# A change to a kernel

A Trainium2 kernel in Tile. Each change is traced through the code before it is run; then its result is given, and at the end why.

## The inputs

From the reference program:

~~~python
kernel_name = 'mk_adaln_d1_jaxref_r4_1ace7e'
~~~

The reference program's inputs, by name, type and shape:

~~~text
L0_attn_hidden_states: float32 [4, 512, 1024]
L0_attn_in_proj_w: float32 [1024, 4096]
L0_attn_conv_w: float32 [2048, 4]
L0_attn_conv_b: float32 [2048]
L0_attn_x_proj_w: float32 [96, 2048]
L0_attn_dt_proj_w: float32 [2048, 64]
L0_attn_dt_bias: float32 [2048]
L0_attn_A_log: float32 [2048, 16]
L0_attn_D_param: float32 [2048]
L0_attn_out_proj_w: float32 [1024, 2048]
L0_attn_dt_ln_w: float32 [64]
L0_attn_B_ln_w: float32 [16]
L0_attn_C_ln_w: float32 [16]
L0_ffn_W_res: float32 [16, 1024]
L0_ffn_W_pre: float32 [4, 1024]
L0_ffn_W_post: float32 [4, 1024]
L0_ffn_H_res_base: float32 [4, 4]
L0_ffn_H_pre_base: float32 [4]
L0_ffn_H_post_base: float32 [4]
L0_ffn_gate: float32 [1]
L0_ffn_W_branch: float32 [256, 256]
L0_c: float32 [4, 1024]
L0_wmod: float32 [1024, 6144]
~~~

## The kernel

This version passes the check below. Parts that the changes do not touch are left out, as marked.

~~~python
from contextlib import ExitStack
import concourse.bass as bass
import concourse.tile as tile
from concourse import mybir
from concourse.masks import make_identity
from concourse._compat import with_exitstack
F32 = mybir.dt.float32
AF = mybir.ActivationFunctionType
ALU = mybir.AluOpType
AX = mybir.AxisListType
PSUM = bass.MemoryType.PSUM
DRAM = bass.MemoryType.DRAM
P = 128
B, T, H = 4, 512, 1024
DIN, N, R, KC = 2048, 16, 64, 4
TB = 256
NH = T // TB
NBLK = B * NH
TT = TB // P
# ... lines 20 to 27 stand in the diff
NTT = B * T // P
SINKHORN_ITERS = 50
INV_TAU = 10.0
EPS_RMS = 1e-06
EPS_LN = 1e-05
EPS_FFN = 1.1920929e-07
SA, CA, GA, SB, CB, GB = range(6)
@with_exitstack
def adaln_block(
    ctx: ExitStack,
    tc: tile.TileContext,
    x: bass.AP,
    c_t: bass.AP,
    wmod: bass.AP,
    in_w: bass.AP,
    out_w: bass.AP,
    xproj_w: bass.AP,
    dtproj_w: bass.AP,
    conv_w: bass.AP,
    conv_b: bass.AP,
    dt_bias: bass.AP,
    d_param: bass.AP,
    a_log: bass.AP,
    ln_w: bass.AP,
    w24: bass.AP,
    base24: bass.AP,
    gate: bass.AP,
    w_branch: bass.AP,
    out: bass.AP,
):
# ... lines 58 to 64 stand in the diff
    make_identity(nc, ident)
    nhalf = const.tile([P, 8], F32, name="nhalf")
    pool.memset(nhalf, -0.5)
    mod_t = const.tile([P, 6, HC, B], F32, name="mod_t")
    x1_dram = [dram.tile([TB, H], F32, name=f"x1_{k}", tag=f"x1_{k}") for k in range(NBLK)]
    def rsqrt(dst, src):
        pool.tensor_tensor(dst, src, nhalf[:, : src.shape[1]], ALU.pow)
    def layernorm_stats(pl, xt, n, name):
        st = pl.tile([P, n, 2, 6], F32, name=f"st_{name}", tag="ln_st")
        mv = pl.tile([P, n, 2], F32, name=f"mv_{name}", tag="ln_mv")
        ve = pl.tile([P, n], F32, name=f"ve_{name}", tag="ln_ve")
        for t in range(n):
            for s in range(2):
                vec.bn_stats(st[:, t, s, :], xt[:, t, s * 512 : (s + 1) * 512])
            vec.bn_aggr(mv[:, t, :], st[:, t, :, :])
        vec.tensor_scalar(ve, mv[:, :, 1], EPS_LN, None, ALU.add)
        rs = pl.tile([P, n], F32, name=f"rs_{name}", tag="ln_rs")
        rsqrt(rs, ve)
        return mv, rs
# ... lines 84 to 93 stand in the diff
        load(ct, c_t)
        sc = p1.tile([P, HC, B], F32, name="sc")
        act.activation(sc, ct, AF.Exp, scale=-1.0)
        vec.tensor_scalar(sc, sc, 1.0, None, ALU.add)
# ... lines 98 to 104 stand in the diff
                for j in range(2):
                    for k in range(HC):
                        pe.matmul(
                            pm[:, 2 * q + j, :],
                            w[:, k, j * P : (j + 1) * P],
                            sc[:, k, :],
                            start=(k == 0),
                            stop=(k == HC - 1),
                        )
            m = mod_t[:, kind]
            if kind in (CA, CB):
                vec.tensor_scalar(m, pm, 1.0, None, ALU.add)
            elif kind in (GA, GB):
                sg = p1.tile([P, HC, B], F32, name=f"sg_{kind}", tag="sg")
                vec.tensor_copy(m, pm)
                vec.tensor_scalar(sg, m, 0.0, 2.0, ALU.is_ge, ALU.mult)
                ab = p1.tile([P, HC, B], F32, name=f"ab_{kind}", tag="ab")
                vec.tensor_scalar(ab, m, -1.0, 0.25, ALU.mult, ALU.max)
                vec.tensor_tensor(ab, ab, m, ALU.max)
                vec.scalar_tensor_tensor(m, sg, -1.0, ab, ALU.add, ALU.mult)
            else:
                vec.tensor_copy(m, pm)
        xpw = p1.tile([P, DC, E], F32, name="xpw")
        dtw = p1.tile([R, DIN], F32, name="dtw")
        cw = p1.tile([P, DC, KC], F32, name="cw")
        cb = p1.tile([P, DC], F32, name="cb")
        dtb = p1.tile([P, DC], F32, name="dtb")
# ... lines 132 to 139 stand in the diff
            load(xpw, xproj_w)
            load(lnw, ln_w.partition_broadcast(P))
            load(dtw, dtproj_w)
            load(dtb, dt_bias)
            load(dpar, d_param)
# ... lines 145 to 239 stand in the diff
            rs = p1.tile([P, TT, 3], F32, name=f"rs_{k}", tag="rs")
            vec.tensor_reduce(rs[:, :, 0:1], sq[:, :, :R], AX.X, ALU.add)
            vec.tensor_reduce(
                rs[:, :, 1:3], sq[:, :, R:].rearrange("p t (s n) -> p t s n", n=N), AX.X, ALU.add
            )
            vec.tensor_scalar(rs[:, :, 0:1], rs[:, :, 0:1], 1.0 / R, EPS_RMS, ALU.mult, ALU.add)
            vec.tensor_scalar(rs[:, :, 1:3], rs[:, :, 1:3], 1.0 / N, EPS_RMS, ALU.mult, ALU.add)
            rr = p1.tile([P, TT, 3], F32, name=f"rr_{k}", tag="rr")
            rsqrt(rr.rearrange("p t s -> p (t s)"), rs.rearrange("p t s -> p (t s)"))
            vec.tensor_tensor(
                ss[:, :, :R], ss[:, :, :R], rr[:, :, 0:1].to_broadcast([P, TT, R]), ALU.mult
            )
            for s in range(2):
                seg = ss[:, :, R + s * N : R + (s + 1) * N]
                vec.tensor_tensor(
# ... lines 255 to 394 stand in the diff
        ps_bc = ph.enter_context(tc.tile_pool(name="ps_bc", bufs=2, space=PSUM))
        ps_tr = ph.enter_context(tc.tile_pool(name="ps_ft", bufs=4, space=PSUM))
        ps_lg = ph.enter_context(tc.tile_pool(name="ps_lg", bufs=2, space=PSUM))
        w24_sb = p1.tile([P, HC, NL], F32, name="w24_sb")
        load(w24_sb, w24)
        base = p1.tile([P, NL], F32, name="base")
        load(base, base24.partition_broadcast(P))
        wbr = p1.tile([P, C // P, C], F32, name="wbr")
        load(wbr, w_branch)
        gt = p1.tile([P, 1], F32, name="gt")
        load(gt, gate.partition_broadcast(P))
        gm = p1.tile([P, 1], F32, name="gm")
        act.activation(gt, gt, AF.Exp, scale=-1.0)
        vec.tensor_scalar(gt, gt, 1.0, None, ALU.add)
        vec.reciprocal(gt, gt)
        vec.tensor_scalar(gm, gt, -1.0, 1.0, ALU.mult, ALU.add)
        ones = p1.tile([P, P], F32, name="ones")
        pool.memset(ones, 1.0)
        x1 = p1.tile([P, NTT, H], F32, name="x1")
        h2 = p1.tile([P, NTT, H], F32, name="h2")
        lg = p1.tile([P, NTT, NL], F32, name="lg")
        rows = {}
        def mod_rows(b, kind):
            t = p1.tile([P, H], F32, name=f"row_{b}_{kind}", tag=f"row_{kind}")
            rows[b, kind] = t
            for q in range(2):
                pb = ps_bc.tile([P, 4, P], F32, name=f"pb_{b}_{kind}_{q}", tag="bc")
                for i in range(4):
                    dg = p2.tile([P, P], F32, name=f"dg_{b}_{kind}_{q}_{i}", tag="dg")
                    vec.tensor_scalar(
                        dg, ident, mod_t[:, kind, 4 * q + i, b : b + 1], None, ALU.mult
                    )
                    pe.matmul(pb[:, i, :], ones, dg, start=True, stop=True)
                act.copy(t[:, q * 512 : (q + 1) * 512], pb.rearrange("p i c -> p (i c)"))
        def front(i):
            b, r = divmod(i, T // P)
            src = x1_dram[i // TT]
            load(x1[:, i, :], src[(i % TT) * P : (i % TT + 1) * P, :])
            mv, rs = layernorm_stats(p2, x1[:, i : i + 1, :], 1, f"f{i}")
            hh = h2[:, i, :]
            vec.tensor_scalar(hh, x1[:, i, :], mv[:, 0, 0:1], rs, ALU.subtract, ALU.mult)
            vec.tensor_tensor(hh, hh, rows[b, CB], ALU.mult)
            pool.tensor_tensor(hh, hh, rows[b, SB], ALU.add)
            junk = p1.tile([P, H], F32, name=f"junk_{i}", tag="junk")
            ms = p2.tile([P, 1], F32, name=f"ms_{i}", tag="ms")
            act.activation(junk, hh, AF.Square, accum_out=ms)
            vec.tensor_scalar(ms, ms, 1.0 / H, EPS_FFN, ALU.mult, ALU.add)
            r2 = p2.tile([P, 1], F32, name=f"r2_{i}", tag="r2")
            rsqrt(r2, ms)
            ht = p2.tile([P, HC, P], F32, name=f"hft_{i}", tag="hft")
            for q in range(2):
                pt = ps_tr.tile([P, 4, P], F32, name=f"pft_{i}_{q}", tag="tr")
                for j in range(4):
                    h0 = (4 * q + j) * P
                    pe.transpose(pt[:, j, :], hh[:, h0 : h0 + P], ident)
                act.copy(ht[:, 4 * q : 4 * q + 4, :], pt)
            pl = ps_lg.tile([P, NL], F32, name=f"plg_{i}", tag="lg")
            for j in range(HC):
                pe.matmul(pl, ht[:, j, :], w24_sb[:, j, :], start=(j == 0), stop=(j == HC - 1))
            vec.scalar_tensor_tensor(lg[:, i, :], pl, r2, base, ALU.mult, ALU.add)
        HT = NTT // 2
        hres = p1.tile([P, NTT, NS, NS], F32, name="hres")
        hpp = p1.tile([P, NTT, 2, NS], F32, name="hpp")
        def sinkhorn(hf):
            ts_ = slice(hf * HT, (hf + 1) * HT)
            sh = [P, HT, NS, NS]
            def small(name):
                return p1.tile([P, HT, NS], F32, name=f"{name}_{hf}")
            z = p1.tile(sh, F32, name=f"z_{hf}")
            w = p1.tile(sh, F32, name=f"zw_{hf}")
            nu, nv, mx, sm = small("nu"), small("nv"), small("mx"), small("sm")
            vec.tensor_scalar(
                z, lg[:, ts_, : NS * NS].rearrange("p t (i j) -> p t i j", j=NS), INV_TAU, None,
                ALU.mult,
            )
            pool.memset(nv, 0.0)
            def over_i(v):
                return v.unsqueeze(2).to_broadcast(sh)
            def over_j(v):
                return v.unsqueeze(3).to_broadcast(sh)
            def half_step(new, old, along_old, along_new, view):
                vec.tensor_tensor(w, z, along_old(old), ALU.subtract)
                vec.tensor_reduce(mx, view(w), AX.X, ALU.max)
                vec.tensor_tensor(w, w, along_new(mx), ALU.subtract)
                act.activation(w, w, AF.Exp)
                vec.tensor_reduce(sm, view(w), AX.X, ALU.add)
                act.activation(sm, sm, AF.Ln)
                vec.tensor_tensor(new, mx, sm, ALU.add)
                yield
            for _ in range(SINKHORN_ITERS):
                yield from half_step(nu, nv, over_i, over_j, lambda a: a)
                yield from half_step(
# ... lines 487 to 489 left out
            vec.tensor_tensor(w, z, over_j(nu), ALU.subtract)
            vec.tensor_tensor(w, w, over_i(nv), ALU.subtract)
            act.activation(w, w, AF.Exp)
            vec.tensor_scalar(hr, w, gt, None, ALU.mult)
            dg = hr.rearrange("p t i j -> p t (i j)")[:, :, 0 : NS * NS : NS + 1]
            vec.tensor_scalar(dg, dg, gm, None, ALU.add)
        def softmaxes(hf):
            ts_ = slice(hf * HT, (hf + 1) * HT)
# ... lines 498 to 500 left out
            src = lg[:, ts_, NS * NS :].rearrange("p t (s n) -> p t s n", n=NS)
            vec.tensor_reduce(s, src, AX.X, ALU.max)
            vec.tensor_tensor(v, src, s.unsqueeze(3).to_broadcast(sh), ALU.subtract)
            act.activation(v, v, AF.Exp)
            vec.tensor_reduce(s, v, AX.X, ALU.add)
            vec.reciprocal(s, s)
            vec.tensor_tensor(v, v, s.unsqueeze(3).to_broadcast(sh), ALU.mult)
        ybr = {}
        def branch(i):
            hs = [h2[:, i, n * C : (n + 1) * C] for n in range(NS)]
            xp = p2.tile([P, C], F32, name=f"xpre_{i}", tag="xpre")
            act.activation(xp, hs[0], AF.Copy, scale=hpp[:, i, 0, 0:1])
            for n in range(1, NS):
                vec.scalar_tensor_tensor(xp, hs[n], hpp[:, i, 0, n : n + 1], xp, ALU.mult, ALU.add)
            pt = ps_tr.tile([P, C // P, P], F32, name=f"pxt_{i}", tag="tr")
            for j in range(C // P):
                pe.transpose(pt[:, j, :], xp[:, j * P : (j + 1) * P], ident)
            xt = p2.tile([P, C // P, P], F32, name=f"xpt_{i}", tag="xpt")
            act.copy(xt, pt)
            py = ps_tr.tile([P, C], F32, name=f"pyb_{i}", tag="tr")
            for j in range(C // P):
                pe.matmul(py, xt[:, j, :], wbr[:, j, :], start=(j == 0), stop=(j == C // P - 1))
            yb = p1.tile([P, C], F32, name=f"yb_{i}", tag="yb", bufs=HT)
            act.copy(yb, py)
            ybr[i] = yb
        def mix(i):
            b = i // (T // P)
            hs = [h2[:, i, n * C : (n + 1) * C] for n in range(NS)]
            o = p2.tile([P, NS, C], F32, name=f"o_{i}", tag="o")
            for n in range(NS):
                act.activation(o[:, n, :], ybr[i], AF.Copy, scale=hpp[:, i, 1, n : n + 1])
                for m in range(NS):
                    vec.scalar_tensor_tensor(
                        o[:, n, :], hs[m], hres[:, i, n, m : m + 1], o[:, n, :], ALU.mult, ALU.add
                    )
            of = o.rearrange("p n c -> p (n c)")
            pool.tensor_tensor(of, of, rows[b, GB], ALU.mult)
            vec.tensor_tensor(of, of, x1[:, i, :], ALU.add)
            r = i % (T // P)
            load(out[b, r * P : (r + 1) * P, :], of)
        for hf in range(2):
            for i in range(hf * HT, (hf + 1) * HT):
                if i % (T // P) == 0:
                    for kind in (CB, SB):
                        mod_rows(i // (T // P), kind)
# ... lines 546 to 548 left out
        while runs:
            for g in list(runs):
                if next(g, runs) is runs:
                    runs.remove(g)
        for i in range(NTT):
            if i % (T // P) == 0:
                mod_rows(i // (T // P), GB)
            branch(i)
            mix(i)
def kernel(**inputs):
# ... lines 559 to 566 left out
    arrays = {
        "x": at["hidden_states"],
        "c_t": chunks(a["L0_c"].T),
        "wmod": a["L0_wmod"].reshape(HC, P, 6 * H // TB, TB).transpose(2, 1, 0, 3),
        "in_w": at["in_proj_w"].reshape(HC, P, 2 * NP, TB).transpose(2, 1, 0, 3),
        "out_w": at["out_proj_w"].reshape(HC, P, DC, P).transpose(0, 3, 2, 1),
# ... lines 573 to 589 left out
    args = [
        nc.dram_tensor(k, v.shape, mybir.dt.from_np(v.dtype), kind="ExternalInput").ap()
        for k, v in arrays.items()
    ]
    args.append(nc.dram_tensor("out_dram", (B, T, H), F32, kind="ExternalOutput").ap())
# ... lines 595 to 598 left out
~~~

## The check

Each version is built for the chip and then run in the instruction-level simulator with its race detector on. The run must end, and the outputs must be finite and agree with the reference within bounds. A version can fail by a data race, a semaphore race, a deadlock, NaN or inf, wrong values, a read of memory that it has not written, or a refusal by the build. The simulator fills memory that was never written with NaN and refuses most reads of bytes that still belong to an earlier tile. Tile gives a tile its slot at its first write; tiles of one tag take their slots in the order in which the code first writes them, while other ready work may be reordered; a deadlock over slots is found when the kernel is built.

## Change 1, to the kernel above

~~~diff
--- before.py
+++ after.py
@@ -20,8 +20,10 @@
 HC = H // P
 DC = DIN // P
 NP = DC // 2
-G = 4
-NG = N // G
+PAD = KC - 1
+QC = 4
+NQ = DC // QC
+GB_ = 4
 E = R + 2 * N
 NS, C = 4, 256
 NL = NS * NS + 2 * NS
@@ -58,7 +60,7 @@
     nc = tc.nc
     vec, act, pool, pe = nc.vector, nc.scalar, nc.gpsimd, nc.tensor
     load = nc.sync.dma_start
-    act.preload_act_table_set("natural_log_exp_and_others")
+    act.preload_act_table_set("exp_and_others")
     const = ctx.enter_context(tc.tile_pool(name="const", bufs=1))
     dram = ctx.enter_context(tc.tile_pool(name="dram", bufs=1, space=DRAM))
     ident = const.tile([P, P], F32, name="ident")
@@ -84,10 +86,9 @@
     with ExitStack() as ph:
         p1 = ph.enter_context(tc.tile_pool(name="p1", bufs=1))
         p2 = ph.enter_context(tc.tile_pool(name="p2", bufs=2))
-        ps_mm = ph.enter_context(tc.tile_pool(name="ps_mm", bufs=3, space=PSUM))
-        ps_da = ph.enter_context(tc.tile_pool(name="ps_da", bufs=3, space=PSUM))
-        ps_y = ph.enter_context(tc.tile_pool(name="ps_y", bufs=1, space=PSUM))
-        ps_tr = ph.enter_context(tc.tile_pool(name="ps_tr", bufs=1, space=PSUM))
+        ps_ht = ph.enter_context(tc.tile_pool(name="ps_ht", bufs=2, space=PSUM))
+        ps_da = ph.enter_context(tc.tile_pool(name="ps_da", bufs=2, space=PSUM))
+        ps_mm = ph.enter_context(tc.tile_pool(name="ps_mm", bufs=2, space=PSUM))
         def wtile(name):
             return p1.tile([P, HC, TB], F32, name=name, tag="wts", bufs=3)
         ct = p1.tile([P, HC, B], F32, name="ct")
@@ -98,7 +99,7 @@
         vec.reciprocal(sc, sc)
         vec.tensor_tensor(sc, sc, ct, ALU.mult)
         def modulation(kind):
-            pm = ps_tr.tile([P, HC, B], F32, name=f"pm_{kind}", tag="tr")
+            pm = ps_mm.tile([P, HC, B], F32, name=f"pm_{kind}", tag="mm")
             for q in range(4):
                 w = wtile(f"wm_{kind}_{q}")
                 load(w, wmod[kind * 4 + q])
@@ -132,8 +133,7 @@
         dpar = p1.tile([P, DC], F32, name="dpar")
         aneg = p1.tile([P, DC, N], F32, name="aneg")
         lnw = p1.tile([P, E], F32, name="lnw")
-        hist = p1.tile([P, DC, KC - 1], F32, name="hist")
-        state = p1.tile([P, DC, N], F32, name="state")
+        state = p1.tile([P, N, DC], F32, name="state")
         def load_constants():
             load(cw, conv_w)
             load(cb, conv_b)
@@ -145,95 +145,113 @@
             load(aneg, a_log)
             act.activation(aneg, aneg, AF.Exp)
             vec.tensor_scalar(aneg, aneg, -1.0, None, ALU.mult)
-        def log_sigmoid_exp(t, src):
-            act.activation(t, src, AF.Abs)
-            act.activation(t, t, AF.Exp, scale=-1.0)
-            act.activation(t, t, AF.Ln, bias=1.0)
-            vec.scalar_tensor_tensor(t, src, 0.0, t, ALU.min, ALU.subtract)
-            act.activation(t, t, AF.Exp)
-        xts, hts, xcs, bcs, dtrs = {}, {}, {}, {}, {}
+        def quad_tile(name, tag, bufs):
+            return p1.tile([P, QC, TB], F32, name=name, tag=tag, bufs=bufs)
+        def scratch(name):
+            return quad_tile(name, "tmp", 2)
+        hts, xcs, bts, cts, ets, szs, dts, us, accs, ys = ({} for _ in range(10))
         def stage_norm(k):
             b, half = divmod(k, NH)
-            xt = p1.tile([P, TT, H], F32, name=f"xt_{k}", tag="xt", bufs=2)
-            xts[k] = xt
+            xt = p1.tile([P, TT, H], F32, name=f"xt_{k}", tag="xt")
             load(xt, x[b, half * TB : (half + 1) * TB, :].rearrange("(t p) h -> p t h", p=P))
             mv, rs = layernorm_stats(p2, xt, TT, f"a{k}")
-            xn = p1.tile([P, TT, H], F32, name=f"xn_{k}", tag="xn")
+            nm = p2.tile([P, TT], F32, name=f"nm_{k}", tag="nm")
+            vec.scalar_tensor_tensor(nm, mv[:, :, 0], -1.0, rs, ALU.mult, ALU.mult)
             for t in range(TT):
-                vec.tensor_scalar(
-                    xn[:, t, :], xt[:, t, :], mv[:, t, 0:1], rs[:, t : t + 1],
-                    ALU.subtract, ALU.mult,
+                act.activation(
+                    xt[:, t, :], xt[:, t, :], AF.Identity,
+                    bias=nm[:, t : t + 1], scale=rs[:, t : t + 1],
                 )
-            ht = p2.tile([P, HC, TB], F32, name=f"ht_{k}", tag="ht")
+            ht = p2.tile([P, HC, PAD + TB], F32, name=f"ht_{k}", tag="ht")
             hts[k] = ht
+            if half == 0:
+                pool.memset(ht[:, :, :PAD], 0.0)
+            else:
+                pool.tensor_copy(ht[:, :, :PAD], hts[k - 1][:, :, TB:])
             for q in range(HC // 2):
-                pt = ps_tr.tile([P, 2, TB], F32, name=f"pt_{k}_{q}", tag="tr")
+                pt = ps_mm.tile([P, 2, TB], F32, name=f"pt_{k}_{q}", tag="mm")
                 for j in range(2):
                     for t in range(TT):
                         h0 = (2 * q + j) * P
                         pe.transpose(
-                            pt[:, j, t * P : (t + 1) * P], xn[:, t, h0 : h0 + P], ident
+                            pt[:, j, t * P : (t + 1) * P], xt[:, t, h0 : h0 + P], ident
                         )
                 for j in range(2):
                     i = 2 * q + j
                     act.activation(
-                        ht[:, i, :], pt[:, j, :], AF.Identity,
+                        ht[:, i, PAD:], pt[:, j, :], AF.Identity,
                         bias=mod_t[:, SA, i, b : b + 1], scale=mod_t[:, CA, i, b : b + 1],
                     )
-        def project(k, p, what):
-            w = wtile(f"wi_{what}_{k}_{p}")
+                yield 256
+        def stage_x(k, p):
+            w = wtile(f"wx_{k}_{p}")
             load(w, in_w[p])
-            pp = ps_mm.tile([P, 2, TB], F32, name=f"pp_{what}_{k}_{p}", tag="mm")
-            for j in range(2):
-                for i in range(HC):
-                    pe.matmul(
-                        pp[:, j, :],
-                        w[:, i, j * P : (j + 1) * P],
-                        hts[k][:, i, :],
-                        start=(i == 0),
-                        stop=(i == HC - 1),
-                    )
-            return pp
-        def stage_x(k, p):
-            half = k % NH
-            pp = project(k, p, "x")
-            cs = slice(2 * p, 2 * p + 2)
-            xp = p2.tile([P, 2, TB + KC - 1], F32, name=f"xp_{k}_{p}", tag="xp")
-            if half == 0:
-                pool.memset(xp[:, :, : KC - 1], 0.0)
-            else:
-                pool.tensor_copy(xp[:, :, : KC - 1], hist[:, cs, :])
-            act.copy(xp[:, :, KC - 1 :], pp)
-            if half < NH - 1:
-                pool.tensor_copy(hist[:, cs, :], xp[:, :, TB:])
-            xc = p1.tile([P, 2, TB], F32, name=f"xc_{k}_{p}", tag="xc", bufs=18)
-            xcs[k, p] = xc
+            q = p // 2
+            if p % 2 == 0:
+                xcs[k, q] = quad_tile(f"xc_{k}_{q}", "xc", 6)
+            xc = xcs[k, q]
             for j in range(2):
                 i = 2 * p + j
+                c = i % QC
+                pp = ps_mm.tile([P, PAD + TB], F32, name=f"pp_{k}_{i}", tag="mm")
+                for h in range(HC):
+                    pe.matmul(
+                        pp, w[:, h, j * P : (j + 1) * P], hts[k][:, h, :],
+                        start=(h == 0), stop=(h == HC - 1),
+                    )
+                    if h % 2:
+                        yield 2 * TB
                 act.activation(
-                    xc[:, j, :], pp[:, j, :], AF.Identity,
+                    xc[:, c, :], pp[:, PAD:], AF.Identity,
                     bias=cb[:, i : i + 1], scale=cw[:, i, KC - 1 : KC],
                 )
                 for tap in range(KC - 1):
                     vec.scalar_tensor_tensor(
-                        xc[:, j, :], xp[:, j, tap : tap + TB], cw[:, i, tap : tap + 1],
-                        xc[:, j, :], ALU.mult, ALU.add,
-                    )
-            sg = p1.tile([P, 2, TB], F32, name=f"sx_{k}_{p}", tag="sg_x")
-            log_sigmoid_exp(sg, xc)
-            vec.tensor_tensor(xc, xc, sg, ALU.mult)
+                        xc[:, c, :], pp[:, tap : tap + TB], cw[:, i, tap : tap + 1], xc[:, c, :],
+                        ALU.mult, ALU.add,
+                    )
+            if p % 2:
+                sg = scratch(f"sx_{k}_{q}")
+                act.activation(sg, xc, AF.Tanh, scale=0.5)
+                act.activation(sg, sg, AF.Copy, scale=0.5, bias=0.5)
+                pool.tensor_tensor(xc, xc, sg, ALU.mult)
+        def stage_z(k, q):
+            sz = p1.tile([P, TT, 2, 2 * P], F32, name=f"sz_{k}_{q}", tag="sz", bufs=2)
+            szs[k, q] = sz
+            sg = scratch(f"sgz_{k}_{q}").rearrange("p a b -> p (a b)").rearrange(
+                "p (t s c) -> p t s c", t=TT, s=2
+            )
+            for s in range(2):
+                p = 2 * q + s
+                w = wtile(f"wz_{k}_{p}")
+                load(w, in_w[NP + p])
+                pz = ps_mm.tile([P, TT, 2 * P], F32, name=f"pz_{k}_{p}", tag="mm")
+                for t in range(TT):
+                    for h in range(HC):
+                        pe.matmul(
+                            pz[:, t, :], hts[k][:, h, PAD + t * P : PAD + (t + 1) * P], w[:, h, :],
+                            start=(h == 0), stop=(h == HC - 1),
+                        )
+                        if h % 2:
+                            yield 2 * TB
+                act.activation(sg[:, :, s, :], pz, AF.Tanh, scale=0.5)
+                act.copy(sz[:, :, s, :], pz)
+            act.activation(sg, sg, AF.Copy, scale=0.5, bias=0.5)
+            pool.tensor_tensor(sz, sz, sg, ALU.mult)
         def stage_bc(k):
-            px = ps_tr.tile([P, TT, E], F32, name=f"px_{k}", tag="tr")
+            px = ps_mm.tile([P, TT, E], F32, name=f"px_{k}", tag="mm")
             for t in range(TT):
                 for i in range(DC):
                     pe.matmul(
                         px[:, t, :],
-                        xcs[k, i // 2][:, i % 2, t * P : (t + 1) * P],
+                        xcs[k, i // QC][:, i % QC, t * P : (t + 1) * P],
                         xpw[:, i, :],
                         start=(i == 0),
                         stop=(i == DC - 1),
                     )
-            ss = p1.tile([P, TT, E], F32, name=f"ss_{k}", tag="ss")
+                    if i % 4 == 3:
+                        yield 512
+            ss = p2.tile([P, TT, E], F32, name=f"ss_{k}", tag="ss")
             sq = p1.tile([P, TT, E], F32, name=f"sq_{k}", tag="sq")
             act.copy(ss, px)
             act.activation(sq, ss, AF.Square)
@@ -255,140 +273,226 @@
                     seg, seg, rr[:, :, s + 1 : s + 2].to_broadcast([P, TT, N]), ALU.mult
                 )
             vec.tensor_tensor(ss, ss, lnw.unsqueeze(1).to_broadcast([P, TT, E]), ALU.mult)
-            pt = ps_tr.tile([E, TB], F32, name=f"pe_{k}", tag="tr")
+            cts[k] = ss[:, :, R + N :]
+            pt = ps_mm.tile([E, TB], F32, name=f"pe_{k}", tag="mm")
             for t in range(TT):
                 pe.transpose(pt[:, t * P : (t + 1) * P], ss[:, t, :], ident)
             et = p2.tile([E, TB], F32, name=f"et_{k}", tag="et")
-            dtrs[k] = et
+            ets[k] = et
             act.copy(et, pt)
-            bcd = dram.tile([2 * N, TB], F32, name=f"bcd_{k}", tag=f"bcd_{k}")
-            load(bcd, et[R:E, :])
-            got = []
+            bcd = dram.tile([N, TB], F32, name=f"bcd_{k}", tag=f"bcd_{k}")
+            load(bcd, et[R : R + N, :])
+            bts[k] = bcd
+            yield 256
+        def load_b(k, q, g):
+            t = p1.tile([P, GB_, TB], F32, name=f"b_{k}_{q}_{g}", tag="b", bufs=4)
+            load(t, bts[k][g * GB_ : (g + 1) * GB_, :].partition_broadcast(P))
+            return t
+        def stage_dt(k, q):
+            dv = quad_tile(f"dv_{k}_{q}", "dv", 2)
+            dts[k, q] = dv
             for s in range(2):
-                for g in range(NG):
-                    t = p1.tile([P, G, TB], F32, name=f"bc_{k}_{s}_{g}", tag=f"bc_{s}_{g}")
-                    n0 = s * N + g * G
-                    load(t, bcd[n0 : n0 + G, :].partition_broadcast(P))
-                    got.append(t)
-            bcs[k] = got
-        def stage_scan(k, p):
+                pd = ps_mm.tile([P, 2, TB], F32, name=f"pd_{k}_{q}_{s}", tag="mm")
+                for j in range(2):
+                    i = QC * q + 2 * s + j
+                    pe.matmul(
+                        pd[:, j, :], dtw[:, i * P : (i + 1) * P], ets[k][:R, :],
+                        start=True, stop=True,
+                    )
+                for j in range(2):
+                    i = QC * q + 2 * s + j
+                    act.activation(
+                        dv[:, 2 * s + j, :], pd[:, j, :], AF.Softplus, bias=dtb[:, i : i + 1]
+                    )
+            xc = xcs[k, q]
+            u = quad_tile(f"u_{k}_{q}", "u", 2)
+            us[k, q] = u
+            pool.tensor_tensor(u, dv, xc, ALU.mult)
+            xd = scratch(f"xd_{k}_{q}")
+            for c in range(QC):
+                i = QC * q + c
+                act.activation(xd[:, c, :], xc[:, c, :], AF.Copy, scale=dpar[:, i : i + 1])
+            acc = p1.tile([P, TT, QC * P], F32, name=f"acc_{k}_{q}", tag="acc", bufs=2)
+            accs[k, q] = acc
+            for t in range(TT):
+                pa = ps_mm.tile([P, QC * P], F32, name=f"pa_{k}_{q}_{t}", tag="mm")
+                for c in range(QC):
+                    pe.transpose(
+                        pa[:, c * P : (c + 1) * P], xd[:, c, t * P : (t + 1) * P], ident
+                    )
+                act.copy(acc[:, t, :], pa)
+        def stage_out(k, i):
+            b, half = divmod(k, NH)
+            q = i // 2
+            if i % 2 == 0:
+                ao = p1.tile([P, 2, TB], F32, name=f"ao_{k}_{q}", tag="ao")
+                stage_out.ao = ao
+            ao = stage_out.ao
+            w = p1.tile([P, DC, P], F32, name=f"wo_{k}_{i}", tag="wts", bufs=3)
+            load(w, out_w[i])
+            po = ps_mm.tile([P, TB], F32, name=f"po_{k}_{i}", tag="mm")
+            for d in range(DC):
+                pe.matmul(
+                    po, w[:, d, :], ys[k, d // QC][:, d % QC, :],
+                    start=(d == 0), stop=(d == DC - 1),
+                )
+                if d % 2:
+                    yield 2 * TB
+            act.activation(
+                ao[:, i % 2, :], po, AF.Copy, scale=mod_t[:, GA, i, b : b + 1]
+            )
+            if i % 2:
+                hs = slice(q * 2 * P, (q + 1) * 2 * P)
+                xr = p2.tile([P, TT, 2 * P], F32, name=f"xr_{k}_{q}", tag="xr")
+                load(
+                    xr,
+                    x[b, half * TB : (half + 1) * TB, hs].rearrange("(t p) h -> p t h", p=P),
+                )
+                pt = ps_mm.tile([P, TT, 2, P], F32, name=f"pr_{k}_{q}", tag="mm")
+                for t in range(TT):
+                    for j in range(2):
+                        pe.transpose(pt[:, t, j, :], ao[:, j, t * P : (t + 1) * P], ident)
+                vec.tensor_tensor(xr, pt.rearrange("p t j c -> p t (j c)"), xr, ALU.add)
+                load(x1_dram[k].rearrange("(t p) h -> p t h", p=P)[:, :, hs], xr)
+                yield 256
+        def stage_mod(kind):
+            modulation(kind)
+            yield 2 * HC * TB
+        def run_all(gens):
+            for g in gens:
+                for _ in g:
+                    pass
+        def beside(work, steps):
+            total = sum(cost for _, cost in work)
+            done, step = 0, 0
+            queue = [g for g, _ in work]
+            while True:
+                step += 1
+                while queue and done < total * step / steps:
+                    got = next(queue[0], None)
+                    if got is None:
+                        queue.pop(0)
+                    else:
+                        done += got
+                if step >= steps:
+                    run_all(queue)
+                    queue = []
+                yield
+        def quad(k, q, filler, nxt):
             half = k % NH
-            xc = xcs[k, p]
-            pz = project(k, NP + p, "z")
-            sz = p2.tile([P, 2, TB], F32, name=f"sz_{k}_{p}", tag="sz")
-            log_sigmoid_exp(sz, pz)
-            vec.tensor_tensor(sz, sz, pz, ALU.mult)
-            pd = ps_mm.tile([P, 2, TB], F32, name=f"pd_{k}_{p}", tag="mm")
-            dv = p2.tile([P, 2, TB], F32, name=f"dv_{k}_{p}", tag="dv")
-            for j in range(2):
-                i = 2 * p + j
-                pe.matmul(
-                    pd[:, j, :], dtw[:, i * P : (i + 1) * P], dtrs[k][:R, :], start=True, stop=True
+            dv, u, acc = dts[k, q], us[k, q], accs[k, q]
+            bt = None
+            late = None
+            def collect(n, w):
+                ht = ps_ht.tile([P, TT, QC * P], F32, name=f"hq_{k}_{q}_{n}", tag="hq")
+                for c in range(QC):
+                    for t in range(TT):
+                        pe.transpose(
+                            ht[:, t, c * P : (c + 1) * P], w[:, c, t * P : (t + 1) * P], ident
+                        )
+                def add():
+                    for t in range(TT):
+                        vec.scalar_tensor_tensor(
+                            acc[:, t, :], ht[:, t, :], cts[k][:, t, n : n + 1], acc[:, t, :],
+                            ALU.mult, ALU.add,
+                        )
+                return add
+            for n in range(N):
+                if n % GB_ == 0:
+                    bt = load_b(k, q, n // GB_)
+                w = quad_tile(f"w_{k}_{q}_{n}", "wk", 4)
+                pool.tensor_tensor(
+                    w, u, bt[:, n % GB_, :].unsqueeze(1).to_broadcast([P, QC, TB]), ALU.mult
                 )
-                act.activation(dv[:, j, :], pd[:, j, :], AF.Identity, bias=dtb[:, i : i + 1])
-            ev = p1.tile([P, 2, TB], F32, name=f"ev_{k}_{p}", tag="ev")
-            lv = p1.tile([P, 2, TB], F32, name=f"lv_{k}_{p}", tag="lv")
-            act.activation(ev, dv, AF.Abs)
-            act.activation(ev, ev, AF.Exp, scale=-1.0)
-            act.activation(lv, ev, AF.Ln, bias=1.0)
-            vec.scalar_tensor_tensor(dv, dv, 0.0, lv, ALU.max, ALU.add)
-            vec.tensor_scalar(lv, ev, 1.0, -1.0, ALU.add, ALU.add)
-            vec.tensor_tensor(ev, ev, lv, ALU.subtract)
-            vec.tensor_tensor(dv, dv, ev, ALU.add)
-            u = p2.tile([P, 2, TB], F32, name=f"u_{k}_{p}", tag="u")
-            vec.tensor_tensor(u, dv, xc, ALU.mult)
-            py = ps_y.tile([P, 2, TB], F32, name=f"py_{k}_{p}", tag="y")
-            for j in range(2):
-                i = 2 * p + j
-                for g in range(NG):
-                    w = p1.tile([P, G, TB], F32, name=f"w_{k}_{i}_{g}", tag="wk", bufs=6)
-                    pool.tensor_tensor(
-                        w, bcs[k][g], u[:, j, :].unsqueeze(1).to_broadcast([P, G, TB]), ALU.mult
-                    )
-                    for m in range(G // 2):
-                        da = ps_da.tile([P, 2, TB], F32, name=f"da_{k}_{i}_{g}_{m}", tag="da")
-                        for q in range(2):
-                            n = g * G + 2 * m + q
-                            act.activation(
-                                da[:, q, :], dv[:, j, :], AF.Exp, scale=aneg[:, i, n : n + 1]
-                            )
-                        for q in range(2):
-                            n = g * G + 2 * m + q
-                            h = w[:, 2 * m + q, :]
-                            vec.tensor_tensor_scan(
-                                h, da[:, q, :], h,
-                                state[:, i, n : n + 1] if half else 0.0,
-                                ALU.mult, ALU.add,
-                            )
-                    if half < NH - 1:
-                        act.copy(state[:, i, g * G : (g + 1) * G], w[:, :, TB - 1])
-                    vec.tensor_tensor(w, w, bcs[k][NG + g], ALU.mult)
-                    ns = G
-                    if g == 0:
-                        ns = G // 2
-                        vec.tensor_tensor(w[:, :ns, :], w[:, :ns, :], w[:, ns:, :], ALU.add)
-                    for m in range(ns):
-                        pe.matmul(
-                            py[:, j, :], ident, w[:, m, :],
-                            start=(g == 0 and m == 0),
-                            stop=(g == NG - 1 and m == ns - 1),
+                for s in range(2):
+                    da = ps_da.tile([P, 2, TB], F32, name=f"da_{k}_{q}_{n}_{s}", tag="da")
+                    for j in range(2):
+                        i = QC * q + 2 * s + j
+                        act.activation(
+                            da[:, j, :], dv[:, 2 * s + j, :], AF.Exp, scale=aneg[:, i, n : n + 1]
                         )
-                vec.scalar_tensor_tensor(
-                    xc[:, j, :], xc[:, j, :], dpar[:, i : i + 1], py[:, j, :], ALU.mult, ALU.add
-                )
-            pool.tensor_tensor(xc, xc, sz, ALU.mult)
-        def stage_out(k, q):
-            b = k // NH
-            po = ps_mm.tile([P, 2, TB], F32, name=f"po_{k}_{q}", tag="mm")
-            ao = p2.tile([P, 2, TB], F32, name=f"ao_{k}_{q}", tag="ao")
-            for j in range(2):
-                i = 2 * q + j
-                w = p1.tile([P, DC, P], F32, name=f"wo_{k}_{i}", tag="wts", bufs=3)
-                load(w, out_w[i])
-                for d in range(DC):
-                    pe.matmul(
-                        po[:, j, :], w[:, d, :], xcs[k, d // 2][:, d % 2, :],
-                        start=(d == 0), stop=(d == DC - 1),
-                    )
-                act.activation(
-                    ao[:, j, :], po[:, j, :], AF.Copy, scale=mod_t[:, GA, i, b : b + 1]
-                )
-            pt = ps_tr.tile([P, TT, 2, P], F32, name=f"pr_{k}_{q}", tag="tr")
-            for t in range(TT):
+                    for j in range(2):
+                        i = QC * q + 2 * s + j
+                        h = w[:, 2 * s + j, :]
+                        vec.tensor_tensor_scan(
+                            h, da[:, j, :], h,
+                            state[:, n, i : i + 1] if half else 0.0,
+                            ALU.mult, ALU.add,
+                        )
+                if half < NH - 1:
+                    act.copy(state[:, n, QC * q : QC * (q + 1)], w[:, :, TB - 1])
+                add = collect(n, w)
+                if late:
+                    late()
+                late = add
+                next(filler)
+                if n == N // 2 and nxt:
+                    stage_dt(*nxt)
+            late()
+            pool.tensor_tensor(
+                acc, acc, szs[k, q].rearrange("p t s c -> p t (s c)"), ALU.mult
+            )
+            y = quad_tile(f"y_{k}_{q}", "y", 5)
+            ys[k, q] = y
+            for s in range(2):
+                py = ps_mm.tile([P, 2, TB], F32, name=f"py_{k}_{q}_{s}", tag="mm")
                 for j in range(2):
-                    pe.transpose(pt[:, t, j, :], ao[:, j, t * P : (t + 1) * P], ident)
-            xo = p1.tile([P, TT, 2 * P], F32, name=f"xo_{k}_{q}", tag="xo")
-            hs = slice(q * 2 * P, (q + 1) * 2 * P)
-            vec.tensor_tensor(
-                xo, pt.rearrange("p t j c -> p t (j c)"), xts[k][:, :, hs], ALU.add
-            )
-            load(x1_dram[k].rearrange("(t p) h -> p t h", p=P)[:, :, hs], xo)
+                    c = 2 * s + j
+                    for t in range(TT):
+                        pe.transpose(
+                            py[:, j, t * P : (t + 1) * P], acc[:, t, c * P : (c + 1) * P], ident
+                        )
+                act.copy(y[:, 2 * s : 2 * s + 2, :], py)
+        XC, ZC, OC = 2 * HC * TB, 4 * HC * TB, DC * TB
+        NC, BC = HC * P, 2 * DC * P
+        def work_of(k):
+            w = []
+            def norm():
+                if k + 1 < NBLK:
+                    w.append((stage_norm(k + 1), NC))
+            def xs(lo, hi):
+                if k + 1 < NBLK:
+                    w.extend((stage_x(k + 1, p), XC) for p in range(lo, hi))
+            def outs(lo, hi):
+                if k > 0:
+                    w.extend((stage_out(k - 1, i), OC + P * (i % 2)) for i in range(lo, hi))
+            norm()
+            xs(0, 1)
+            if k == 0:
+                w.append((stage_mod(GA), 2 * HC * TB))
+            outs(0, 4)
+            xs(1, 2)
+            outs(4, 8)
+            w.append((stage_z(k, 1), ZC))
+            if k == NBLK - 1:
+                w.append((stage_mod(SB), 2 * HC * TB))
+            xs(2, 5)
+            w.append((stage_z(k, 2), ZC))
+            if k == NBLK - 1:
+                w.append((stage_mod(CB), 2 * HC * TB))
+            xs(5, 8)
+            if k + 1 < NBLK:
+                w.append((stage_bc(k + 1), BC))
+            w.append((stage_z(k, 3), ZC))
+            if k + 1 < NBLK:
+                w.append((stage_z(k + 1, 0), ZC))
+            else:
+                w.append((stage_mod(GB), 2 * HC * TB))
+            return w
         modulation(SA)
         modulation(CA)
-        stage_norm(0)
         load_constants()
-        for p in range(NP):
-            stage_x(0, p)
-        stage_bc(0)
-        modulation(GA)
+        run_all([stage_norm(0)])
+        run_all(stage_x(0, p) for p in range(NP))
+        run_all([stage_bc(0)])
+        stage_dt(0, 0)
+        run_all([stage_z(0, 0)])
         for k in range(NBLK):
-            for p in range(NP):
-                stage_scan(k, p)
-                if k > 0 and p < 2:
-                    stage_out(k - 1, 2 * p)
-                    stage_out(k - 1, 2 * p + 1)
-                if k + 1 < NBLK:
-                    if p == 1:
-                        stage_norm(k + 1)
-                    if 2 <= p < 6:
-                        stage_x(k + 1, 2 * (p - 2))
-                        stage_x(k + 1, 2 * (p - 2) + 1)
-                    if p == 6:
-                        stage_bc(k + 1)
-                elif 2 <= p < 5:
-                    modulation((SB, CB, GB)[p - 2])
-        for q in range(HC // 2):
-            stage_out(NBLK - 1, q)
+            filler = beside(work_of(k), NQ * N)
+            for q in range(NQ):
+                nxt = (k, q + 1) if q + 1 < NQ else (k + 1, 0)
+                quad(k, q, filler, nxt if nxt[0] < NBLK else None)
+        run_all(stage_out(NBLK - 1, i) for i in range(HC))
     with ExitStack() as ph:
         p1 = ph.enter_context(tc.tile_pool(name="f1", bufs=1))
         p2 = ph.enter_context(tc.tile_pool(name="f2", bufs=2))
~~~

### Trace

1. Hunks, in order.
 - Constants: `G`, `NG` go; `PAD = 3`, `QC = 4`, `NQ = DC // QC = 4`, `GB_ = 4` come.
 - Table preload: `exp_and_others`.
 - PSUM pools: `ps_ht`, `ps_da`, `ps_mm`, two bufs each; `modulation` moves its `pm` to tag `mm`.
 - `hist` goes; `state` becomes `[P, N, DC]`.
 - `stage_norm`, `stage_x`, `stage_z`, `stage_bc`, `stage_out`, `stage_mod` become generators that yield costs. `stage_norm` keeps a three-column history in `ht`. `stage_z` fills `szs[k, q]` (tag `sz`, bufs 2).
 - `stage_dt` fills `dts`, `us`, `accs`. `quad` scans, transposes into `ps_ht`, accumulates in `acc`, multiplies by `szs[k, q]`, writes `ys` (tag `y`, bufs 5).
 - `beside` and `work_of` interleave the generators with `quad`'s 64 steps per block.

2. PSUM banks. `hq` is `[P, 2, 512]` fp32, 4 KiB, two banks; two bufs give 4. `da` is 2 KiB, one bank; two bufs give 2. The largest `mm` tile is `[P, 2, 256]`, one bank; two bufs give 2. The sum is 8 of 8. `pp` at 259 fp32 is 1036 bytes, inside one bank. Each transpose or matmul output stays within a bank: `ht[:, t, ...]` starts at t·2 KiB. This closes.

3. SBUF in `p1`/`p2`, the large tags: `wts` 24 KiB, `xc` 24, `ht` 16.2, `y` 20, `b` 16, `wk` 16, `tmp`, `sz`, `dv`, `u`, `acc`, `xt`, `dtw` 8 each, `xpw` 6, `xr` 4, and about 15 of small tiles and the const pool. That is near 200 KiB at most against about 208 KiB; the small tiles are rounded up here, and an exact sum gives less (near 190). No refusal is seen.

4. Engine legality. The Pool instructions that are added (`w`, `xc`, `sz`, `u`, `acc`, the `ht` memset and copy) all take SBUF operands; none names a PSUM tile, which the Trainium skill's PSUM page forbids for GpSimd. `vec.scalar_tensor_tensor(acc..., ht...)` has one PSUM tensor. `vec.tensor_tensor(xr, pt, xr)` has one PSUM tensor. The scan has `da` in PSUM and `h` in SBUF. `AF.Softplus` is a new function; whether the simulator has it is not shown. This part stands with that reservation.

5. History. `ht[:, :, :PAD]` is zero for half 0, otherwise copied from `hts[k - 1][:, :, TB:]`, columns 256 to 258, the last three tokens. Projecting zeros gives zeros, as the old padding did. The tap slices `tap : tap + TB` and `PAD:` cover 259 columns. The numbers agree.

6. Slots of `mm`. A generator may pause with one `pp`, `pz`, `px` or `po` open. Only one generator runs at a time (`queue[0]`), so one slot is held and `stage_dt`'s `pd` and `pa`, or the `py` tiles, use the other in turn. The same holds for `tmp`: one paused `sgz`, one `xd`. No cycle appears here.

7. The question that matters for a Python-driven interleave: is each value written before the code that reads it is traced? `quad` calls `next(filler)` 16 times, then reads `szs[k, q]`. So `stage_z(k, 1)` has to be finished by step 32, `stage_z(k, 2)` by 48 and `stage_z(k, 3)` by 64. Costs: `XC = 2*8*256 = 4096`, `ZC = 8192`, `OC = 4096`, `NC = 1024`, `BC = 4096`. Yielded sums: x 4096, z 8192, norm 1024, bc 4352, even out 4096, odd out 4352, where `work_of` counts 4224.

8. Block k = 0. Total is 1024 + 8·4096 + 4096 (GA) + 4·8192 + 4096 = 74752, 1168 per step. `stage_z(0, 1)` ends at 1024 + 4096 + 4096 + 4096 + 8192 = 21504, step 19, before 32. z2 ends at 41984, step 36, before 48. bc ends at 54272 + 4352 = 58624, step 51, before `stage_dt(1, 0)` after step 57. z3 ends at 66816, step 58. Slots of `sz`: z2's first write falls after step 29, and `sz(0,0)` was last read after step 16. Block 0 holds.

9. Blocks k = 1 and 2. Total is 1024 + 32768 + 33280 + 32768 + 4096 = 103936, 1624 per step. Before z1: norm 1024, x0 4096, outs 0–3 16896, x1 4096, outs 4–7 16896, together 43008; z1 ends at 51200. The target at step 32 is 51968, above 51200, so z1 is drained, including the code after its last yield. It holds by 768. The `y` slot for `y(k,1)` also closes: outs end at 43008, step 27.

10. Block k = 3, where `k + 1 < NBLK` is false: norm, all `xs` and bc drop out. Total is outs 33280 + z1..z3 24576 + SB, CB, GB 12288 = 70144, 1096 per step. The list begins with `outs(0, 4)` and `outs(4, 8)`, because `xs(1, 2)` adds nothing, then `stage_z(3, 1)`. The outs yield 33792 in fact.

11. At step 32 the target is 32·1096 = 35072. After the outs, z1 is resumed at 33792 and yields 512 each time: 34304, 34816, 35328. It stops there, with `s = 0`, `t = 0`, h up to 5. Done so far in `stage_z(3, 1)`: `szs[k, q] = sz`, the load of `w`, and six matmuls into `pz`. Neither `act.copy(sz[:, :, s, :], pz)` has been traced; the first needs 33792 + 4096 = 37888, step 35, and the second 41984, step 39.

12. Then quad (3, 1) ends: `late()`, then `pool.tensor_tensor(acc, acc, szs[k, q]...)`. The key exists, since the generator sets it at its start, so no Python KeyError stops the trace. The instruction reads tile `sz_3_1`, to which no write precedes it in code order. Tile orders by traced accesses, so the later copies come out as writes after this read, and nothing makes the read wait for them. The tile has no slot yet either, since a slot comes at the first write. Could the check of `step >= steps` drain the queue? Only at step 64. Nothing closes it.

13. Remaining places. For k = 3, z2: outs 33792 + z1 8192 + SB 4096 + z2 8192 = 54272, while step 48 reaches 52608. So the second half of `sz_3_2` is also unwritten at its read. z3 ends at 66560 + 0 after CB: 54272 + 4096 + 8192 = 66560, step 61, before 64. `stage_dt` for k = 3 uses `ets[3]` and `xcs[3, *]`, made in block 2. `ys(2, *)` is read by outs ending at step 31, before `y(3, 1)` is written.

14. Weighing. The read of `sz_3_1` before any write is fixed by the Python trace, so it is met on every schedule. It is expected to surface as a refused read of unwritten or foreign bytes; a builder complaint or a slot deadlock over a tile read before its first write is the nearest alternative, since how the builder treats such a read is not shown. The forecast is a failure by reading memory that was never written.

Verdict before the run: it reads memory that it has not written, or goes out of bounds (chance of passing: 5 in 100).

### Result

The version read memory that it had not written, or went out of bounds.

~~~text
RuntimeError: Attempt to read data for sbuf tensor sz_7_1_18734 (id: 1238) accessed memory that's potentially conflicting with
  - sz_6_3_17372 (line 219, id: 1150)
~~~

## Trying a fix

Steps 11 and 12 found it, with the last block called 3. B * NH makes NBLK 8, so it is block 7: quad (7, 1) reads sz_7_1 before its copies, while the bytes still belong to sz_6_3. A finished-stage guard covers step 13's sz_7_2 too.

~~~diff
--- before.py
+++ after.py
@@ -151,4 +151,5 @@
             return quad_tile(name, "tmp", 2)
         hts, xcs, bts, cts, ets, szs, dts, us, accs, ys = ({} for _ in range(10))
+        zdone = set()
         def stage_norm(k):
             b, half = divmod(k, NH)
@@ -239,4 +240,5 @@
             act.activation(sg, sg, AF.Copy, scale=0.5, bias=0.5)
             pool.tensor_tensor(sz, sz, sg, ALU.mult)
+            zdone.add((k, q))
         def stage_bc(k):
             px = ps_mm.tile([P, TT, E], F32, name=f"px_{k}", tag="mm")
@@ -430,4 +432,6 @@
                     stage_dt(*nxt)
             late()
+            while (k, q) not in zdone:
+                next(filler)
             pool.tensor_tensor(
                 acc, acc, szs[k, q].rearrange("p t s c -> p t (s c)"), ALU.mult
~~~

The loop traces every write of sz before the product reads it. In block 7 it adds about seven filler steps after step 32; z2 then ends before its own read, and z3 first writes sz well after sz_7_1 was read. Blocks 0 to 6 need no extra step. No tile is added, and no slot cycle shows. What remains is a fault in the values, such as Softplus, that the stopped run hid. Chance of passing: 85 in 100.

The patched version passed the check.

The pass bears out the cause: with z traced to its end before the product, the values agree; the patched version was not run on a chip. This cures the fault. It gives up a little interleaving: in block 7, seven filler steps are traced in one lump after step 32. `stage_bc(k + 1)`, which has to be traced before `stage_dt(k + 1, 0)`, still rests on cost counts alone, with no guard. At (7, 2) and (7, 3) the loop finds its stage finished.

## Why change 1 failed

The rule is in the code and Tile's tracing: dependencies follow traced order, so a write traced later cannot feed the read. A dictionary entry shows only that the tile object exists. Before the change, `stage_scan` traced `pz`, the writes of `sz` and their use in one call, so no budget stood between them. A chip would be harmed (not run): the code multiplies `acc` by stale bytes.

The trace in hindsight. Steps 10 to 12 decided it, with the right cause and arithmetic. False on the block count:
- Step 9, "Blocks k = 1 and 2": this schedule covers k = 1 to 6.
- Step 10, "Block k = 3, where `k + 1 < NBLK` is false": the last block is k = 7.
- Steps 11 to 14 carry this on; "reads tile `sz_3_1`" should be `sz_7_1`, and `sz_3_2` should be `sz_7_2`.

The costs recount correctly. The result settles step 14's doubt: the build accepted the early read and the simulator refused it. The pass also settles step 3's space and step 4's reservation about `AF.Softplus`. Step 13's second late stage, z2 at 54272 against 52608, is gone in the patched version: the filler has made 55 steps when quad (7, 2) reaches its guard, a target of 60280.

To carry over. Where generators are interleaved by a cost budget, compute for every form of the work list, the shortened last block above all, whether each producer has traced its last write to a result by the step at which that result is read, or guard the read as this patch does. A dictionary entry made before the tile's writes hides a late producer.
